# A change to a kernel

A Trainium2 kernel in raw Bass. Each change is traced through the code before it is run; then its result is given, and at the end why.

## The inputs

From the reference program:

~~~python
kernel_name = 'mk_xattn_seq_d1_seqx_r8_5d478d'
_drawn_inputs = setup_inputs
def setup_inputs(seed: int=0):
    np.random.seed(seed)
    _w = jnp.asarray
    def _rec_inputs():
        import jax
        import jax.numpy as jnp
        _rk = jax.random.key(seed)
        x = -0.0002928 + 1 * jax.random.normal(jax.random.fold_in(_rk, 1), (1, 1024, 128), jnp.float32)
        _lenS = 1024 - jax.random.randint(jax.random.fold_in(_rk, 7), (1,), 0, max(1, 1024 // 4) + 1, jnp.int32)
        _lenS2 = 6404 - jax.random.randint(jax.random.fold_in(_rk, 8), (1,), 0, max(1, 6404 // 4) + 1, jnp.int32)
        _ctx_1024P = jax.random.normal(jax.random.fold_in(_rk, 11), (1, 16, 128), jnp.float32)
        _ctx_1024c = jax.random.dirichlet(jax.random.fold_in(_rk, 511), 0.3 * jnp.ones((16,), jnp.float32), (1, 6404))
        _ctx_1024t = jnp.einsum('bsk,bkd->bsd', _ctx_1024c, _ctx_1024P)
        _ctx_1024t = _ctx_1024t * jax.lax.rsqrt(jnp.mean(jnp.square(_ctx_1024t)) + 1e-12) * 0.953939
        ctx_1024 = -1.39393e-06 + 0.999914 * (_ctx_1024t + 0.3 * jax.random.normal(jax.random.fold_in(_rk, 611), (1, 6404, 128), jnp.float32))
        return (x, ctx_1024)
    x, ctx_1024 = _rec_inputs()
    def _L0_xattn_setup():
        import jax, jax.numpy as jnp
        import numpy as np
        N_HEADS, D_MODEL, D_K, D_V = (16, 128, 64, 64)
        B, S = (2, 256)
        key = jax.random.key(seed)
        k = jax.random.split(key, 7)
        s = 1.0 / np.sqrt(D_MODEL)
        return {'input_Q': jax.random.normal(k[0], (B, S, D_MODEL), jnp.float32), 'input_K': jax.random.normal(k[1], (B, S, D_MODEL), jnp.float32), 'input_V': jax.random.normal(k[2], (B, S, D_MODEL), jnp.float32), 'W_Q': jax.random.normal(k[3], (D_MODEL, N_HEADS * D_K), jnp.float32) * s, 'W_K': jax.random.normal(k[4], (D_MODEL, N_HEADS * D_K), jnp.float32) * s, 'W_V': jax.random.normal(k[5], (D_MODEL, N_HEADS * D_V), jnp.float32) * s, 'W_O': jax.random.normal(k[6], (N_HEADS * D_V, D_MODEL), jnp.float32) * s}
    _L0_xattn_all = _L0_xattn_setup()
    _L0_xattn_in = {k: v for k, v in _L0_xattn_all.items() if k in ('W_Q', 'W_K', 'W_V', 'W_O')}
    del _L0_xattn_all
    return {'x': x, 'ctx_1024': ctx_1024, 'L0_xattn_W_Q': _L0_xattn_in['W_Q'], 'L0_xattn_W_K': _L0_xattn_in['W_K'], 'L0_xattn_W_V': _L0_xattn_in['W_V'], 'L0_xattn_W_O': _L0_xattn_in['W_O']}
def setup_inputs(seed=0):
    import zlib
    import numpy as np
    out = dict(_drawn_inputs(seed))
    spreads = {}
    factors = {}
    for name, (base, spread) in spreads.items():
        noise = np.random.default_rng([zlib.crc32(name.encode()), seed]).standard_normal(out[name].shape)
        drawn = base * np.exp(spread * noise) if base else spread * noise
        out[name] = jnp.asarray(drawn.astype(out[name].dtype))
    for name, factor in factors.items():
        out[name] = (out[name] * factor).astype(out[name].dtype)
    return out
~~~

## The kernel

This version passes the check below. Parts that the changes do not touch are left out, as marked.

~~~python
import concourse.bass as bass
from concourse import mybir
from contextlib import ExitStack
F32 = mybir.dt.float32
I32 = mybir.dt.int32
ALU = mybir.AluOpType
ACT = mybir.ActivationFunctionType
AX = mybir.AxisListType
def cross_attention_kernel(nc: bass.Bass, xT: bass.AP, x: bass.AP, ctxT: bass.AP, w_q: bass.AP,
                           w_k: bass.AP, w_v: bass.AP, w_o: bass.AP, out: bass.AP):
    D, NQ = xT.shape
    NK = ctxT.shape[1]
    HD = w_q.shape[1]
    DH = 64
    PAIRS = HD // (2 * DH)
    SCALE = float(DH) ** -0.5
    P = 128
    QH = 512
    NQH = NQ // QH
    QT = NQ // P
    PASSES = PAIRS * NQH
# ... lines 22 to 28 stand in the diff
    LEFT_STEP, LEFT_EXP_STEP = 40, 27
    LEFT_WORK = {15: "kl", 17: "vl", 19: "wt", 21: "gl", 23: "sl", 25: "vw"}
    BLOCK = 4
    BK = BLOCK * P
    FULL_BLOCKS = NK // BK
    TAIL_KEYS = NK - FULL_BLOCKS * BK
    TAIL_CHUNKS = CHUNKS - FULL_BLOCKS * BLOCK
    TAIL_COLS = TAIL_CHUNKS * P
    BLOCKS = FULL_BLOCKS + 1
    KEY_COLS = CHUNKS * P
    TAIL_AT = FULL_BLOCKS * BK
    AHEAD = 2
    RING = 4
# ... lines 42 to 44 left out
    SQ = 32
    QUADS = P // SQ
    SQUARES = 2 * QH // SQ
# ... lines 48 to 58 stand in the diff
            return (LEFT_WORK[c], 0, 0)
        if h == 0:
            if t == 0 and c in (0, 1, 7):
                return {0: ("k", 0, 1), 1: ("v", 0, 1), 7: ("q", 0, 1)}[c]
            at = c - 2 if t == 0 else c
            if at >= 0 and at % 4 == 0 and at // 4 + 2 < BLOCKS:
                return ("k", pair, at // 4 + 2)
            if at >= 2 and at % 4 == 2 and at // 4 + 2 < BLOCKS:
                return ("v", pair, at // 4 + 2)
        elif pair + 1 < PAIRS and c in (0, 36, 38, 40, 42, 44):
            n = (0, 36, 38, 40, 42, 44).index(c)
            return (("q", "q", "k", "v", "k", "v")[n], pair + 1, (0, 1, 0, 0, 1, 1)[n])
        return None
# ... lines 72 to 78 stand in the diff
    with ctx:
        def sb(name, shape, dt=F32):
            return ctx.enter_context(nc.sbuf_tensor(name, shape, dt))
        def pb(name, shape):
            return ctx.enter_context(nc.psum_tensor(name, shape, F32))
        def sem(name):
            return ctx.enter_context(nc.semaphore(name))
        xT_sb = sb("xT_sb", [P, NQ])
        x_sb = sb("x_sb", [P, QT, D])
        wo_sb = sb("wo_sb", [P, PAIRS, D])
        wq_sb = sb("wq_sb", [P, HD])
        wk_sb = sb("wk_sb", [P, HD])
# ... lines 91 to 97 stand in the diff
        o_a = sb("o_a", [P, QH])
        o_b = sb("o_b", [P, QH])
        inv_sum = sb("inv_sum", [P, QH])
# ... lines 101 to 108 left out
        v_wide = sb("v_wide", [P, PAIRS * (LEFT_ROWS + 2 * LEFT)])
        g_left = sb("g_left", [P, LEFT_ROWS])
        p_left = sb("p_left", [P, QH])
        vw_left = sb("vw_left", [P, 2, D])
        inv_left = sb("inv_left", [P, QH])
        left_rows = sb("left_rows", [LEFT, 2 * QH])
        limits = sb("limits", [P, 2, PASSES])
        attn = sb("attn", [P, PAIRS, NQ])
# ... lines 117 to 121 left out
        ones = sb("ones", [P, DH])
# ... lines 123 to 142 left out
        w_ps = pb("w_ps", [P, 2, QH])
        kq_ps, v_ps = w_ps[:, 0, :], w_ps[:, 1, :]
        y_ps = [s_ps[:, 0, 0:D], s_ps[:, 0, QH:QH + D], s_ps[:, 1, 0:D], s_ps[:, 1, QH:QH + D],
# ... lines 146 to 150 left out
        first_w_loaded = {kind: sem(f"first_w{kind}_loaded") for kind in "kqv"}
# ... lines 152 to 156 left out
        work_ready = sem("work_ready")
        scores_ready = sem("scores_ready")
        probs_ready = sem("probs_ready")
        sums_done = sem("sums_done")
        pv_done = sem("pv_done")
# ... lines 162 to 168 stand in the diff
        quad_rows_loaded = sem("quad_rows_loaded")
        rows_summed = sem("rows_summed")
        inv_rows_ready = sem("inv_rows_ready")
        inv_lines_ready = sem("inv_lines_ready")
        inv_written = sem("inv_written")
        inv_loaded = sem("inv_loaded")
        limits_done = sem("limits_done")
        left_zeroed = sem("left_zeroed")
        v_left_ready = sem("v_left_ready")
        left_ready = sem("left_ready")
# ... lines 179 to 184 stand in the diff
        y_done = sem("y_done")
        y_taken = sem("y_taken")
# ... lines 187 to 209 left out
        g_vp_ready = sem("g_vp_ready")
        g_pv_done = sem("g_pv_done")
# ... lines 212 to 221 stand in the diff
            return v_wide[part(head), :].rearrange("p (n m) -> p n m", n=PAIRS)[:, :, head * LEFT:(head + 1) * LEFT]
        def banks_of(found):
            if found == FIRST[0]:
                return [s_ps[:, 1, 0:QH], s_ps[:, 1, 0:QH]]
            if found in (FIRST[1], FIRST[3]):
                return [o_ps[:, 0, :], o_ps[:, 1, :]]
            return [w_ps[:, 0, :], w_ps[:, 1, :]]
        def first_key(found):
            return P if found == FIRST[2] else 0
        def pieces_of(found):
            one, two = banks_of(found)
            if found == FIRST[0]:
                return one[part(0), 0:P], k_all[part(0), 0:P], two[part(1), 0:P], k_all[part(1), 0:P]
            w = QH // 2
            return one[:, 0:w], q_sb[:, 0, 0:w], two[:, 0:w], q_sb[:, 0, w:QH]
        def target_of(found):
            kind, at, b = found
            if kind == "a":
# ... lines 240 to 252 stand in the diff
        G_TAKES = G_BLOCKS + CHUNKS
        def g_loops(eng, per_pair, per_tile, per_head):
            with eng.Fori(0, PAIRS) as pair:
                per_pair(pair)
                with eng.Fori(0, QT) as t:
                    per_tile(pair, t)
                    for head in range(2):
                        per_head(pair, t, head, 2 * QT * pair + 2 * t + head)
# ... lines 261 to 274 left out
        def _(sp):
# ... lines 276 to 279 left out
            sp.dma_start(ctx_all[:, 0:P], ctxT[:, 0:P]).then_inc(chunk_loaded, 16)
            sp.dma_start(ctx_all[:, P:BK], ctxT[:, P:BK]).then_inc(ctx_loaded[0], 16)
            sp.dma_start(wv_sb[:, 0:2 * DH], w_v[:, 0:2 * DH]).then_inc(first_w_loaded["v"], 16)
            load_ctx(1)
            sp.dma_start(xT_sb[:, QH:NQ], xT[:, QH:NQ]).then_inc(x_loaded[1], 16)
            for b in range(2, BLOCKS):
                load_ctx(b)
            for w_sb, w in ((wq_sb, w_q), (wk_sb, w_k), (wv_sb, w_v)):
                sp.dma_start(w_sb[:, 2 * DH:HD], w[:, 2 * DH:HD]).then_inc(rest_w_loaded, 16)
            sp.dma_start(x_sb[:, :, :], x.rearrange("(t p) d -> p t d", p=P)).then_inc(xres_loaded, 16)
            sp.dma_start(wo_sb[:, :, :], w_o.rearrange("(t p) d -> p t d", p=P)).then_inc(xres_loaded, 16)
            def load_left(t):
                pair, h = t // 2, t % 2
                if t == 0:
                    sp.wait_ge(left_ready, 1)
                else:
                    sp.wait_ge(left_added, t)
                for head in range(2):
# ... lines 298 to 305 stand in the diff
                sp.wait_ge(inv_lines_ready, t + 1)
                sp.dma_start(inv_dram[t, :].rearrange("(j a) -> j a", a=SQ), inv_lines[:, :]).then_inc(inv_written, 16)
                sp.wait_ge(inv_written, 16 * (t + 1))
                if t > 0:
                    sp.wait_ge(norm_done, t)
                for head in range(2):
                    sp.dma_start(inv_sum[part(head), :], inv_dram[t, head * QH:(head + 1) * QH]
                                 .partition_broadcast(DH)).then_inc(inv_loaded, 16)
# ... lines 314 to 321 stand in the diff
                    sp.wait_ge(g_taken, G_TAKES * 2 * QT * pair + 1)
                    for n, w in enumerate((w_q, w_k, w_v)):
                        sp.dma_start(g_w[:, n, :], w[:, bass.ds(pair * 2 * DH, 2 * DH)]).then_inc(g_w_loaded, 16)
                def load_blocks(pair, t, head, n):
                    for taken, step in ((0, 1), (G_BLOCKS, BLOCK)):
                        with sp.Fori(0, FULL_BLOCKS) as b:
                            sp.wait_ge(g_taken, G_TAKES * n + b * step + taken + 1)
                            sp.dma_start(ctx_all[:, 0:BK], ctxT[:, bass.ds(b * BK, BK)]).then_inc(g_ctx_loaded, 16)
                g_loops(sp, load_weights, g_nothing, load_blocks)
            def store(turn, groups):
                for n in groups:
                    sp.wait_ge(ln_done, QT * turn + 2 * n + 2)
                    sp.dma_start(out_t[:, 2 * n:2 * n + 2, :], y[:, 2 * n:2 * n + 2, :]).then_inc(stored, 16)
            def general_and_store():
                general()
                store(1, range(QT // 2))
                sp.wait_ge(stored, 2 * 16 * (QT // 2))
# ... lines 339 to 342 left out
            sp.wait_ge(stored, 16 * (QT // 2))
            if_general(sp, chosen, general_and_store)
        @block.gpsimd
        def _(pool):
            nc.gpsimd.memset(ctx_all[:, NK:KEY_COLS], 0.0).then_inc(consts_ready, 1)
            nc.gpsimd.memset(ones[:, :], 1.0).then_inc(consts_ready, 1)
            nc.gpsimd.memset(identity[:, :], 0.0).then_inc(identity_ready, 1)
            pool.wait_ge(identity_ready, 1)
            nc.gpsimd.affine_select(out=identity[:, :], in_=identity[:, :], compare_op=ALU.not_equal, fill=1.0,
# ... lines 352 to 358 stand in the diff
                pool.wait_ge(o_b_ready, t + 1)
                nc.gpsimd.tensor_tensor(out=o_b[:, :], in0=o_a[:, :], in1=o_b[:, :], op=ALU.add).then_inc(o_added, 1)
                pool.wait_ge(o_added, t + 1)
# ... lines 362 to 370 stand in the diff
            def scores(u):
                t, c = place(u)
# ... lines 373 to 375 left out
                if u == 0:
                    pe.wait_ge(work_ready, COUNT["q", 0, 0])
                    pe.wait_ge(first_copied, COUNT["q", 0, 0])
                if c == 0 and u > 0:
                    pe.wait_ge(work_ready, COUNT["q", pair, h])
                if u == 1:
                    pe.wait_ge(work_ready, COUNT["k", 0, 0])
                if u > 0 and c % BLOCK == 0 and h == 0:
                    pe.wait_ge(work_ready, COUNT["k", pair, c // BLOCK])
                for half in range(2):
                    for head in range(2):
                        last = nc.tensor.matmul(s_ps[part(half), u % 2, head * QH:(head + 1) * QH],
                                                k_all[part(head), c * P + half * DH:c * P + (half + 1) * DH],
                                                q_sb[part(head), pair % 2, h * QH:(h + 1) * QH], start=True, stop=True)
                last.then_inc(scores_ready, 1)
            def product(u):
# ... lines 392 to 395 left out
                if c % BLOCK == 0 and t % 2 == 0:
                    pe.wait_ge(work_ready, COUNT["v", t // 2, c // BLOCK])
                pe.wait_ge(probs_ready, u + 1)
                for rows in range(2):
# ... lines 400 to 406 stand in the diff
                banks = banks_of(found)
                if kind == "a":
                    pe.wait_ge(first_w_loaded["k"], 16)
                    pe.wait_ge(chunk_loaded, 16)
                    nc.tensor.matmul(banks[0][:, 0:P], wk_sb[:, 0:P], ctx_all[:, 0:P],
                                     start=True, stop=True).then_inc(work_done, 1)
                    return
                if found in WHOLE:
                    pe.wait_ge(first_w_loaded["q"], 16)
                    pe.wait_ge(x_loaded[0], 16)
                    for n in range(2):
                        last = nc.tensor.matmul(banks[n][:, 0:QH // 2], wq_sb[:, 0:P],
                                                xT_sb[:, n * (QH // 2):(n + 1) * (QH // 2)], start=True, stop=True)
                    last.then_inc(work_done, 1)
                    return
                if found == FIRST[3]:
                    pe.wait_ge(first_copied, COUNT["q", 0, 0])
                    pe.wait_ge(work_ready, COUNT["q", 0, 0])
                if found not in FIRST:
                    pe.wait_ge(work_ready, COUNT[found] - 1)
                if kind in "kqv":
                    if at == 0:
                        pe.wait_ge(first_w_loaded[kind], 16)
                    else:
                        pe.wait_ge(rest_w_loaded, 48)
                if kind in "kv" and at == 0:
                    pe.wait_ge(ctx_loaded[b], 16)
                    if b == FULL_BLOCKS:
# ... lines 435 to 444 stand in the diff
                                last = nc.tensor.matmul(banks[rows][part(half), m * P:(m + 1) * P],
                                                        ctx_all[part(rows), at_key:at_key + DH],
                                                        wv_sb[part(rows), at * P:(at + 1) * P], start=True, stop=True)
                    last.then_inc(work_done, 1)
                    return
                for rows in range(2):
# ... lines 451 to 463 stand in the diff
            def left_work(found):
                kind = found[0]
                pe.wait_ge(work_ready, COUNT[found] - 1)
                pe.wait_ge(rest_w_loaded, 48)
                if kind in ("kl", "vl"):
                    pe.wait_ge(ctx_loaded[FULL_BLOCKS], 16)
                    w_sb = wk_sb if kind == "kl" else wv_sb
                    for pair in range(PAIRS):
                        for rows in range(2):
                            for head in range(2):
                                at = pair * P + head * DH
                                last = nc.tensor.matmul(w_ps[part(head), rows, pair * LEFT:(pair + 1) * LEFT],
                                                        w_sb[part(rows), at:at + DH], ctx_all[part(rows), LEFT_AT:NK],
                                                        start=True, stop=True)
                elif kind == "wt":
                    pe.wait_ge(identity_ready, 2)
                    for pair in range(PAIRS):
                        for rows in range(2):
                            for head in range(2):
                                at = pair * P + head * DH
                                last = nc.tensor.matmul(w_ps[part(head), rows, pair * DH:(pair + 1) * DH],
                                                        wq_sb[part(rows), at:at + DH], identity[part(rows), part(rows)],
                                                        start=True, stop=True)
                elif kind == "gl":
                    for pair in range(PAIRS):
                        for head in range(2):
                            for half in range(2):
                                last = nc.tensor.matmul(w_ps[part(half), head, pair * LEFT:(pair + 1) * LEFT],
# ... lines 492 to 494 left out
                elif kind == "sl":
                    for h in range(NQH):
                        pe.wait_ge(x_loaded[h], 16)
                    for rows in range(2):
                        for h in range(NQH):
                            last = nc.tensor.matmul(w_ps[part(h), rows, :], g_left[part(rows), :],
                                                    xT_sb[part(rows), h * QH:(h + 1) * QH], start=True, stop=True)
                else:
                    pe.wait_ge(xres_loaded, 32)
# ... lines 504 to 514 stand in the diff
            for _ in range(WARM_UP):
                nc.tensor.matmul(s_ps[0:DH, 0, 0:QH // 2], ones[:, :], o_a[:, 0:QH // 2], start=True, stop=True)
            for found in FIRST[:3]:
                work(found)
            scores(0)
            work(FIRST[3])
            scores(1)
            for u in range(UNITS):
                if u + AHEAD < UNITS:
                    scores(u + AHEAD)
                found = work_at(*place(u))
                if found is not None and found[0] in LEFT_WORK.values():
                    left_work(found)
# ... lines 528 to 559 stand in the diff
                    pe.wait_ge(g_w_loaded, 48 * pair + 48)
                    pe.wait_ge(g_taken, G_TAKES * 2 * QT * pair + G_TAKES * 2 * t + 1)
                    nc.tensor.matmul(kq_ps[:, 0:P], g_w[:, 0, :], xT_sb[:, bass.ds(t * P, P)],
                                     start=True, stop=True).then_inc(g_q_done, 1)
                def head_of_tile(pair, t, head, n):
                    rows = slice(head * DH, (head + 1) * DH)
                    def block_scores(b, slot):
                        if slot != TAIL_SLOT:
                            pe.wait_ge(g_ctx_loaded, n * (32 * FULL_BLOCKS) + b * 16 + 16)
                        pe.wait_ge(g_q_ready, QT * pair + t + 1)
                        pe.wait_ge(g_taken, G_TAKES * n + b + 1)
                        cols, at = (TAIL_COLS, TAIL_AT) if slot == TAIL_SLOT else (BK, 0)
# ... lines 572 to 577 left out
                    def block_product(b, slot):
                        if slot != TAIL_SLOT:
                            pe.wait_ge(g_ctx_loaded, n * (32 * FULL_BLOCKS) + b * 16 + (16 * FULL_BLOCKS + 16))
                        for m in range(G_CHUNKS_TAIL if slot == TAIL_SLOT else BLOCK):
# ... lines 582 to 584 left out
                            nc.tensor.matmul(v_ps[:, 0:2 * DH], ctx_all[:, cols:cols + P], g_w[:, 2, :],
# ... lines 586 to 588 left out
                            nc.tensor.matmul(o_ps[rows, 0, 0:P], g_v[:, rows], g_pT[:, :],
                                             start=True, stop=True).then_inc(g_pv_done, 1)
                    g_blocks(pe, block_product)
# ... lines 592 to 598 stand in the diff
            def exps(u):
                if u >= RING:
                    act.wait_ge(pv_done, u - RING + 1)
                    act.wait_ge(sums_done, u - RING + 1)
                act.wait_ge(scores_ready, u + 1)
                nc.scalar.activation(probs[:, u % RING, :], s_ps[:, u % 2, :], ACT.Exp, scale=SCALE).then_inc(probs_ready, 1)
            def copy_first(found):
                mine, target, _, _ = pieces_of(found)
                act.wait_ge(work_done, COUNT[found])
                nc.scalar.activation(target, mine, ACT.Copy).then_inc(first_copied, 1)
            act.dma_start(wq_sb[:, 0:2 * DH], w_q[:, 0:2 * DH]).then_inc(first_w_loaded["q"], 16)
            act.dma_start(xT_sb[:, 0:QH], xT[:, 0:QH]).then_inc(x_loaded[0], 16)
# ... lines 611 to 614 left out
            for u in range(UNITS):
                t, c = place(u)
                if u + AHEAD < UNITS:
                    exps(u + AHEAD)
# ... lines 619 to 625 stand in the diff
                    nc.scalar.activation(o_a[:, :], o_ps[:, 0, :], ACT.Copy).then_inc(o_a_ready, 1)
            def general():
                def head_of_tile(pair, t, head, n):
                    def copy_k(b, slot):
                        cols = TAIL_COLS if slot == TAIL_SLOT else BK
# ... lines 631 to 636 left out
                    def copy_vp(b, slot):
                        for m in range(G_CHUNKS_TAIL if slot == TAIL_SLOT else BLOCK):
                            act.wait_ge(g_vp_done, CHUNKS * n + BLOCK * b + m + 1)
# ... lines 640 to 643 left out
            def roots(turn):
                for n in range(QT // 2):
                    act.wait_ge(inv_var_ready, QT // 2 * turn + n + 1)
# ... lines 647 to 652 left out
            nc.scalar.activation(rstd[:, 0:1], ones[:, 0:1], ACT.Sqrt).then_inc(table_loaded, 1)
# ... lines 654 to 657 left out
        def _(dve):
            nc.vector.memset(o_a[:, :], 0.0).then_inc(zeros_ready, 1)
            nc.vector.memset(limits[:, :, :], 1.0).then_inc(limits_set, 1)
            dve.wait_ge(limits_set, 1)
            def add_banks(target, banks):
# ... lines 663 to 670 stand in the diff
                    nc.vector.tensor_copy(target, mine).then_inc(work_ready, 1)
                    return
                banks = o_ps if found == FIRST[3] else w_ps
# ... lines 674 to 689 stand in the diff
                nc.vector.tensor_tensor(out=sums[0:LEFT, t % 2, :], in0=sums[0:LEFT, t % 2, :], in1=left_rows[:, :],
                                        op=ALU.add).then_inc(left_added, 1)
            def take_left(found):
                kind = found[0]
                dve.wait_ge(work_done, COUNT[found])
                if kind == "kl":
                    last = add_banks(k_left[:, :], w_ps[:, :, 0:PAIRS * LEFT])
# ... lines 697 to 703 stand in the diff
                elif kind == "wt":
                    for n in range(2):
                        last = nc.vector.tensor_copy(wq_turned[:, :, part(n)],
                                                     w_ps[:, n, :].rearrange("p (n d) -> p n d", d=DH))
                elif kind == "gl":
                    for n in range(2):
                        last = nc.vector.tensor_copy(spread(g_left[:, :], n),
                                                     w_ps[:, n, 0:PAIRS * LEFT].rearrange("p (n k) -> p n k", k=LEFT))
# ... lines 712 to 718 stand in the diff
            def turn_sums(t):
                dve.wait_ge(left_added, t + 1)
                dve.wait_ge(sums_done, FULL_CHUNKS * (t + 1))
                nc.vector.transpose(sums_turned[:, :, :].rearrange("p j k -> p (j k)"), sums[:, t % 2, :]).then_inc(turned, 1)
            def fold_sums(t):
                if t > 0:
                    dve.wait_ge(quad_rows_loaded, 16 * QUADS * t)
                dve.wait_ge(turned, t + 1)
                nc.vector.tensor_reduce(out=quad_sums[:, :], in_=sums_turned[:, :, :], axis=AX.X,
                                        op=ALU.add).then_inc(quad_sums_ready, 1)
            def invert_rows(t):
                dve.wait_ge(quad_rows_loaded, 16 * QUADS * (t + 1))
                if t > 0:
                    dve.wait_ge(inv_written, 16 * t)
                nc.vector.tensor_reduce(out=inv_rows[:, :], in_=quad_rows[:, :, :].rearrange("a i j -> a j i"), axis=AX.X,
                                        op=ALU.add).then_inc(rows_summed, 1)
                dve.wait_ge(rows_summed, t + 1)
                nc.vector.reciprocal(inv_rows[:, :], inv_rows[:, :]).then_inc(inv_rows_ready, 1)
                dve.wait_ge(inv_rows_ready, t + 1)
                nc.vector.transpose(inv_lines[:, :], inv_rows[:, :]).then_inc(inv_lines_ready, 1)
                for n in range(2):
                    nc.vector.tensor_reduce(out=limits[0:SQ, n, t:t + 1], in_=inv_rows[:, :], axis=AX.X,
                                            op=(ALU.add, ALU.min)[n]).then_inc(limits_done, 1)
            for found in FIRST:
                take(found)
            for u in range(AHEAD):
# ... lines 745 to 751 stand in the diff
                    nc.vector.tensor_copy(o_b[:, :], o_ps[:, 1, :]).then_inc(o_b_ready, 1)
                found = work_at(t, c)
                if found is not None and found[0] in LEFT_WORK.values():
                    take_left(found)
                elif found is not None:
# ... lines 757 to 763 stand in the diff
                if t > 0 and c == FOLD_STEP:
                    fold_sums(t - 1)
                if t > 0 and c == INV_STEP:
                    invert_rows(t - 1)
            last = PASSES - 1
# ... lines 769 to 781 stand in the diff
                    before = STEPS * (QT // 2 * turn + n)
                    tiles = (2 * n, 2 * n + 1)
                    for t in tiles:
                        dve.wait_ge(y_done, QT * turn + t + 1)
                        nc.vector.tensor_tensor(out=y[:, t, :], in0=y_ps[t], in1=x_sb[:, t, :],
                                                op=ALU.add).then_inc(y_taken, 1)
                    for t in tiles:
                        dve.wait_ge(y_taken, QT * turn + t + 1)
                        nc.vector.bn_stats(stats[:, t, :], y[:, t, :]).then_inc(ln_step, 1)
                    for m, t in enumerate(tiles):
                        dve.wait_ge(ln_step, before + m + 1)
                        nc.vector.bn_aggr(mean_var[:, t, :], stats[:, t, :]).then_inc(ln_step, 1)
                    dve.wait_ge(ln_step, before + 4)
                    ts = slice(2 * n, 2 * n + 2)
                    nc.vector.tensor_scalar(out=inv_var[:, ts], in0=mean_var[:, ts, 1], scalar1=EPS, scalar2=None,
                                            op0=ALU.add).then_inc(ln_step, 1)
                    dve.wait_ge(ln_step, before + 5)
                    nc.vector.reciprocal(inv_var[:, ts], inv_var[:, ts]).then_inc(inv_var_ready, 1)
                    dve.wait_ge(rstd_ready, QT // 2 * turn + n + 1)
                    for t in tiles:
                        nc.vector.tensor_scalar(out=y[:, t, :], in0=y[:, t, :], scalar1=mean_var[:, t, 0:1],
# ... lines 803 to 812 stand in the diff
                                        op=extreme).then_inc(range_step, 1)
            dve.wait_ge(range_step, 2)
            for n, (bound, within) in enumerate(((1 / SUM_LEAST, ALU.is_lt), (1 / SUM_MOST, ALU.is_ge))):
                nc.vector.tensor_scalar(out=in_range[:, n:n + 1], in0=extremes[:, n:n + 1], scalar1=bound, scalar2=None,
                                        op0=within).then_inc(range_step, 1)
# ... lines 818 to 827 stand in the diff
                nc.vector.memset(g_row[:, NK:KEY_COLS], 0.0)
                def queries(pair, t):
                    dve.wait_ge(g_q_done, QT * pair + t + 1)
                    nc.vector.tensor_copy(g_q[:, :], kq_ps[:, 0:P]).then_inc(g_q_ready, 1)
                def head_of_tile(pair, t, head, n):
                    rows = slice(head * DH, (head + 1) * DH)
                    def take_scores(b, slot):
                        cols = TAIL_KEYS if slot == TAIL_SLOT else BK
                        dve.wait_ge(g_s_done, G_BLOCKS * n + b + 1)
                        nc.vector.tensor_copy(g_row[:, bass.ds(b * BK, cols)], s_ps[:, 0, 0:cols]).then_inc(g_taken, 1)
# ... lines 838 to 842 left out
                    nc.vector.tensor_scalar(out=g_bias[:, :], in0=g_max[:, :], scalar1=-SCALE, scalar2=None,
                                            op0=ALU.mult).then_inc(g_row_step, 1)
# ... lines 845 to 891 left out
~~~

## The check

Each version is built for the chip and then run in the instruction-level simulator with its race detector on. The run must end, and the outputs must be finite and agree with the reference within bounds. A version can fail by a data race, a semaphore race, a deadlock, NaN or inf, wrong values, a read of memory that it has not written, or a refusal by the build. The simulator fills memory that was never written with NaN and refuses most reads of bytes that still belong to an earlier tile.

## Change 1, to the kernel above

~~~diff
--- before.py
+++ after.py
@@ -22,7 +22,7 @@
     CHUNKS = -(-NK // P)
     LAST_KEYS = NK - (CHUNKS - 1) * P
     FULL_CHUNKS = NK // P
-    UNITS = PASSES * FULL_CHUNKS + 1
+    UNITS = PASSES * FULL_CHUNKS
     LEFT = LAST_KEYS
     LEFT_AT = FULL_CHUNKS * P
     LEFT_ROWS = 2 * PAIRS * LEFT
@@ -48,11 +48,8 @@
     TURN_STEP, FOLD_STEP, INV_STEP = 2, 4, 9
     assert NQH == 2 and BLOCKS == 13 and TAIL_CHUNKS == 3 and QT == 8
     assert CHUNKS == FULL_CHUNKS + 1 and LEFT_ROWS == DH
-    def chunks_of(t):
-        return CHUNKS if t == PASSES - 1 else FULL_CHUNKS
     def place(u):
-        t = min(u // FULL_CHUNKS, PASSES - 1)
-        return t, u - t * FULL_CHUNKS
+        return u // FULL_CHUNKS, u % FULL_CHUNKS
     def work_at(t, c):
         pair, h = t // 2, t % 2
         if t == 0 and c in LEFT_WORK:
@@ -72,7 +69,7 @@
     FIRST = [("a", 0, 0), ("q", 0, 0), ("k", 0, 0), ("v", 0, 0)]
     WHOLE = FIRST[:2]
     COUNT = {}
-    for found in FIRST + [work_at(t, c) for t in range(PASSES) for c in range(CHUNKS)] + [("d", PASSES - 1, 0)]:
+    for found in FIRST + [work_at(t, c) for t in range(PASSES) for c in range(CHUNKS)]:
         if found is not None:
             COUNT[found] = len(COUNT) + 1
     ctx = ExitStack()
@@ -91,7 +88,7 @@
         wv_sb = sb("wv_sb", [P, HD])
         ctx_all = sb("ctx_all", [P, KEY_COLS])
         k_all = sb("k_all", [P, KEY_COLS])
-        v_all = sb("v_all", [P, CHUNKS, 2 * DH])
+        v_all = sb("v_all", [P, FULL_CHUNKS, 2 * DH])
         q_sb = sb("q_sb", [P, 2, NQ])
         probs = sb("probs", [P, RING, 2 * QH])
         sums = sb("sums", [P, 2, 2 * QH])
@@ -162,7 +159,6 @@
         o_a_ready = sem("o_a_ready")
         o_b_ready = sem("o_b_ready")
         o_added = sem("o_added")
-        inv_ready = sem("inv_ready")
         limits_set = sem("limits_set")
         turned = sem("turned")
         quad_sums_ready = sem("quad_sums_ready")
@@ -179,6 +175,7 @@
         left_loaded = sem("left_loaded")
         left_added = sem("left_added")
         inv_left_loaded = sem("inv_left_loaded")
+        last_inv_left_loaded = sem("last_inv_left_loaded")
         left_norm_done = sem("left_norm_done")
         norm_done = sem("norm_done")
         last_norm_done = sem("last_norm_done")
@@ -212,10 +209,8 @@
         g_attn_done = sem("g_attn_done")
         def part(n):
             return slice(n * DH, (n + 1) * DH)
-        def cols_in(b, pair):
-            if b < FULL_BLOCKS:
-                return BK
-            return TAIL_COLS if pair == PAIRS - 1 else LEFT_AT - TAIL_AT
+        def cols_in(b):
+            return BK if b < FULL_BLOCKS else LEFT_AT - TAIL_AT
         def spread(buf, head):
             return buf.rearrange("p (n h k) -> p n h k", h=2, k=LEFT)[:, :, head, :]
         def spread_wide(head):
@@ -240,13 +235,12 @@
                 return k_all[:, 0:P], P
             if kind == "k":
                 skip = first_key(found)
-                return k_all[:, b * BK + skip:b * BK + cols_in(b, at)], cols_in(b, at) - skip
+                return k_all[:, b * BK + skip:b * BK + cols_in(b)], cols_in(b) - skip
             if kind == "v":
-                n = cols_in(b, at) // P
-                return v_all[:, b * BLOCK:b * BLOCK + n, :].rearrange("p n d -> p (n d)"), cols_in(b, at)
+                n = cols_in(b) // P
+                return v_all[:, b * BLOCK:b * BLOCK + n, :].rearrange("p n d -> p (n d)"), cols_in(b)
             if kind == "q":
                 return q_sb[:, at % 2, b * QH:(b + 1) * QH], QH
-            return inv_sum[:, :], QH
         G_CHUNKS_TAIL = TAIL_CHUNKS
         TAIL_SLOT = FULL_BLOCKS
         G_BLOCKS = BLOCKS
@@ -298,8 +292,8 @@
                     row = h * DH + (2 * pair + head) * LEFT
                     sp.dma_start(left_rows[:, head * QH:(head + 1) * QH], p_left[row:row + LEFT, :]).then_inc(left_loaded, 16)
             load_left(0)
-            sp.wait_ge(left_zeroed, 3)
-            for t in range(PASSES - 1):
+            sp.wait_ge(left_zeroed, 2)
+            for t in range(PASSES):
                 sp.wait_ge(quad_sums_ready, t + 1)
                 for i in range(QUADS):
                     sp.dma_start(quad_rows[:, i, :], quad_sums[i * SQ:(i + 1) * SQ, :]).then_inc(quad_rows_loaded, 16)
@@ -314,8 +308,8 @@
                 for head in range(2):
                     row = t % 2 * DH + (t // 2 * 2 + head) * LEFT
                     sp.dma_start(inv_left[row:row + LEFT, :], inv_dram[t, head * QH:(head + 1) * QH]
-                                 .partition_broadcast(LEFT)).then_inc(inv_left_loaded, 16)
-                if t + 1 < PASSES - 1:
+                                 .partition_broadcast(LEFT)).then_inc(inv_left_loaded if t < PASSES - 1 else last_inv_left_loaded, 16)
+                if t + 1 < PASSES:
                     load_left(t + 1)
             def general():
                 def load_weights(pair):
@@ -352,7 +346,6 @@
                                     base=0, pattern=[[-1, P]], channel_multiplier=1).then_inc(identity_ready, 1)
             nc.gpsimd.memset(v_wide[:, :], 0.0).then_inc(left_zeroed, 1)
             nc.gpsimd.memset(vw_left[:, :, :], 0.0).then_inc(left_zeroed, 1)
-            nc.gpsimd.memset(inv_left[:, :], 1.0).then_inc(left_zeroed, 1)
             for t in range(PASSES - 1):
                 pair, h = t // 2, t % 2
                 pool.wait_ge(o_a_ready, t + 1)
@@ -362,9 +355,9 @@
                 pool.wait_ge(inv_loaded, 32 * (t + 1))
                 nc.gpsimd.tensor_tensor(out=attn[:, pair, h * QH:(h + 1) * QH], in0=o_b[:, :], in1=inv_sum[:, :],
                                         op=ALU.mult).then_inc(norm_done, 1)
-            pool.wait_ge(left_loaded, 32 * (PASSES - 1))
+            pool.wait_ge(left_loaded, 32 * PASSES)
             pool.wait_ge(inv_left_loaded, 32 * (PASSES - 1))
-            nc.gpsimd.tensor_tensor(out=p_left[:, :], in0=p_left[:, :], in1=inv_left[:, :],
+            nc.gpsimd.tensor_tensor(out=p_left[part(0), :], in0=p_left[part(0), :], in1=inv_left[part(0), :],
                                     op=ALU.mult).then_inc(left_norm_done, 1)
         @block.tensor
         def _(pe):
@@ -400,7 +393,7 @@
                     for head in range(2):
                         last = nc.tensor.matmul(o_ps[part(head), rows, :], v_all[part(rows), c, part(head)],
                                                 probs[part(rows), u % RING, head * QH:(head + 1) * QH],
-                                                start=(c == 0), stop=(c == chunks_of(t) - 1))
+                                                start=(c == 0), stop=(c == FULL_CHUNKS - 1))
                 last.then_inc(pv_done, 1)
             def work(found):
                 kind, at, b = found
@@ -435,10 +428,8 @@
                         pe.wait_ge(consts_ready, 2)
                 if kind == "q" and at == 0:
                     pe.wait_ge(x_loaded[b], 16)
-                if kind == "d":
-                    pe.wait_ge(sums_done, UNITS)
                 if kind == "v":
-                    for m in range(cols_in(b, at) // P):
+                    for m in range(cols_in(b) // P):
                         for rows in range(2):
                             for half in range(2):
                                 at_key = b * BK + m * P + half * DH
@@ -451,13 +442,10 @@
                     for head in range(2):
                         if kind == "k":
                             weights = wk_sb[part(rows), at * P + head * DH:at * P + (head + 1) * DH]
-                            moving = ctx_all[part(rows), b * BK + first_key(found):b * BK + cols_in(b, at)]
-                        elif kind == "q":
+                            moving = ctx_all[part(rows), b * BK + first_key(found):b * BK + cols_in(b)]
+                        else:
                             weights = wq_sb[part(rows), at * P + head * DH:at * P + (head + 1) * DH]
                             moving = xT_sb[part(rows), b * QH:(b + 1) * QH]
-                        else:
-                            weights = ones[part(rows), :]
-                            moving = sums[part(rows), at % 2, head * QH:(head + 1) * QH]
                         n = target_of(found)[1]
                         last = nc.tensor.matmul(banks[rows][part(head), 0:n], weights, moving, start=True, stop=True)
                 last.then_inc(work_done, 1)
@@ -504,11 +492,10 @@
                     for pair in range(PAIRS):
                         for rows in range(2):
                             for h in range(NQH):
-                                if 2 * pair + h < PASSES - 1:
-                                    last = nc.tensor.matmul(w_ps[part(h), rows, 0:D],
-                                                            v_wide[part(rows), pair * LEFT_ROWS:(pair + 1) * LEFT_ROWS],
-                                                            wo_sb[part(rows), pair, :], start=(pair == 0),
-                                                            stop=(2 * (pair + 1) + h >= PASSES - 1))
+                                last = nc.tensor.matmul(w_ps[part(h), rows, 0:D],
+                                                        v_wide[part(rows), pair * LEFT_ROWS:(pair + 1) * LEFT_ROWS],
+                                                        wo_sb[part(rows), pair, :], start=(pair == 0),
+                                                        stop=(pair == PAIRS - 1))
                 last.then_inc(work_done, 1)
             pe.wait_ge(consts_ready, 2)
             pe.wait_ge(zeros_ready, 1)
@@ -528,32 +515,31 @@
                 elif found is not None:
                     work(found)
                 product(u)
-            work(("d", PASSES - 1, 0))
-            def project_output(t, pairs, left=True):
+            def project_output(t, pairs, left):
                 for pair in pairs:
+                    if left and pair == PAIRS - 1:
+                        h, at = t // (QT // 2), t % (QT // 2) * P
+                        nc.tensor.matmul(y_ps[t], p_left[:, at:at + P], vw_left[:, h, :], start=False, stop=False)
                     last = nc.tensor.matmul(y_ps[t], attn[:, pair, t * P:(t + 1) * P], wo_sb[:, pair, :],
                                             start=(pair == 0), stop=(pair == PAIRS - 1))
-                    if pair == 0 and left:
-                        h, at = t // (QT // 2), t % (QT // 2) * P
-                        nc.tensor.matmul(y_ps[t], p_left[:, at:at + P], vw_left[:, h, :], start=False, stop=False)
                 return last
             pe.wait_ge(xres_loaded, 32)
             pe.wait_ge(norm_done, PASSES - 1)
             pe.wait_ge(left_norm_done, 1)
             pe.wait_ge(probs_ready, UNITS)
             for t in range(QT // 2):
-                project_output(t, range(PAIRS)).then_inc(y_done, 1)
+                project_output(t, range(PAIRS), True).then_inc(y_done, 1)
             pe.wait_ge(o_added, PASSES)
-            project_output(4, range(PAIRS - 1))
+            for t in (4, 5, 6):
+                project_output(t, range(PAIRS - 1), False)
             pe.wait_ge(last_norm_done, 1)
-            project_output(4, [PAIRS - 1]).then_inc(y_done, 1)
-            project_output(5, range(PAIRS)).then_inc(y_done, 1)
-            pe.wait_ge(work_ready, COUNT["d", PASSES - 1, 0])
-            project_output(6, range(PAIRS)).then_inc(y_done, 1)
+            pe.wait_ge(left_norm_done, 2)
+            for t in (4, 5, 6):
+                project_output(t, [PAIRS - 1], True).then_inc(y_done, 1)
             pe.wait_ge(y_taken, 2)
             pe.wait_ge(exact_ready, 1)
             nc.tensor.matmul(s_ps[0:1, 0, 0:1], exact[:, :], ones[:, 0:1], start=True, stop=True).then_inc(exact_counted, 1)
-            project_output(7, range(PAIRS)).then_inc(y_done, 1)
+            project_output(7, range(PAIRS), True).then_inc(y_done, 1)
             def general():
                 pe.wait_ge(identity_ready, 2)
                 def queries(pair, t):
@@ -592,7 +578,7 @@
                 g_loops(pe, g_nothing, queries, head_of_tile)
                 pe.wait_ge(g_attn_done, 2 * QT * PAIRS)
                 for t in range(QT):
-                    project_output(t, range(PAIRS), left=False).then_inc(y_done, 1)
+                    project_output(t, range(PAIRS), False).then_inc(y_done, 1)
             if_general(pe, load_choice(pe), general)
         @block.scalar
         def _(act):
@@ -619,7 +605,7 @@
                 if t == 0 and c == LEFT_EXP_STEP:
                     act.wait_ge(work_ready, COUNT["sl", 0, 0])
                     nc.scalar.activation(p_left[:, :], p_left[:, :], ACT.Exp, scale=SCALE).then_inc(left_ready, 1)
-                if c == chunks_of(t) - 1:
+                if c == FULL_CHUNKS - 1:
                     act.wait_ge(pv_done, u + 1)
                     if t > 0:
                         act.wait_ge(norm_done, t)
@@ -663,8 +649,6 @@
                 return nc.vector.tensor_reduce(out=target, in_=banks.rearrange("p r n -> p n r"), axis=AX.X, op=ALU.add)
             def take(found):
                 target, n = target_of(found)
-                if found[0] == "d":
-                    dve.wait_ge(norm_done, found[1])
                 dve.wait_ge(work_done, COUNT[found])
                 if found in WHOLE:
                     _, _, mine, target = pieces_of(found)
@@ -674,16 +658,15 @@
                 add_banks(target, banks[:, :, 0:n]).then_inc(work_ready, 1)
             def add_sums(u):
                 t, c = place(u)
-                rows = LAST_KEYS if c == FULL_CHUNKS else P
                 dve.wait_ge(probs_ready, u + 1)
                 if c == 0:
                     nc.vector.tensor_copy(sums[:, t % 2, :], probs[:, u % RING, :]).then_inc(sums_done, 1)
                 else:
                     dve.wait_ge(sums_done, u)
-                    if t < PASSES - 1 and c == LEFT_STEP + AHEAD + 1:
+                    if c == LEFT_STEP + AHEAD + 1:
                         dve.wait_ge(left_added, t + 1)
-                    nc.vector.tensor_tensor(out=sums[0:rows, t % 2, :], in0=sums[0:rows, t % 2, :],
-                                            in1=probs[0:rows, u % RING, :], op=ALU.add).then_inc(sums_done, 1)
+                    nc.vector.tensor_tensor(out=sums[:, t % 2, :], in0=sums[:, t % 2, :],
+                                            in1=probs[:, u % RING, :], op=ALU.add).then_inc(sums_done, 1)
             def add_left(t):
                 dve.wait_ge(left_loaded, 32 * (t + 1))
                 dve.wait_ge(sums_done, FULL_CHUNKS * t + LEFT_STEP + AHEAD + 1)
@@ -697,7 +680,7 @@
                 elif kind == "vl":
                     add_banks(v_left[:, :], w_ps[:, :, 0:PAIRS * LEFT]).then_inc(v_left_ready, 1)
                     dve.wait_ge(v_left_ready, 1)
-                    dve.wait_ge(left_zeroed, 3)
+                    dve.wait_ge(left_zeroed, 2)
                     for head in range(2):
                         last = nc.vector.tensor_copy(spread_wide(head),
                                                      v_left[part(head), :].rearrange("p (n k) -> p n k", k=LEFT))
@@ -712,7 +695,7 @@
                 elif kind == "sl":
                     last = add_banks(p_left[:, :], w_ps[:, :, :])
                 else:
-                    dve.wait_ge(left_zeroed, 3)
+                    dve.wait_ge(left_zeroed, 2)
                     for h in range(NQH):
                         last = add_banks(vw_left[part(h), h, :], w_ps[part(h), :, 0:D])
                 last.then_inc(work_ready, 1)
@@ -745,7 +728,7 @@
                 add_sums(u)
             for u in range(UNITS):
                 t, c = place(u)
-                if c == chunks_of(t) - 1 and t < PASSES - 1:
+                if c == FULL_CHUNKS - 1 and t < PASSES - 1:
                     dve.wait_ge(pv_done, u + 1)
                     if t > 0:
                         dve.wait_ge(norm_done, t)
@@ -757,7 +740,7 @@
                     take(found)
                 if u + AHEAD < UNITS:
                     add_sums(u + AHEAD)
-                if t < PASSES - 1 and c == LEFT_STEP:
+                if c == LEFT_STEP:
                     add_left(t)
                 if t > 0 and c == TURN_STEP:
                     turn_sums(t - 1)
@@ -769,13 +752,9 @@
             dve.wait_ge(o_a_ready, PASSES)
             dve.wait_ge(pv_done, UNITS)
             nc.vector.tensor_tensor(out=o_a[:, :], in0=o_a[:, :], in1=o_ps[:, 1, :], op=ALU.add).then_inc(o_added, 1)
-            take(("d", last, 0))
-            dve.wait_ge(work_ready, COUNT["d", last, 0])
-            nc.vector.reciprocal(inv_sum[:, :], inv_sum[:, :]).then_inc(inv_ready, 1)
-            dve.wait_ge(o_added, PASSES)
-            dve.wait_ge(inv_ready, 1)
-            nc.vector.tensor_tensor(out=attn[:, PAIRS - 1, QH:NQ], in0=o_a[:, :], in1=inv_sum[:, :],
-                                    op=ALU.mult).then_inc(last_norm_done, 1)
+            turn_sums(last)
+            fold_sums(last)
+            invert_rows(last)
             def layer_norm(turn, groups):
                 STEPS = 5
                 for n in groups:
@@ -803,10 +782,7 @@
                                                 scalar2=rstd[:, t:t + 1], op0=ALU.subtract,
                                                 op1=ALU.mult).then_inc(ln_done, 1)
             dve.wait_ge(xres_loaded, 32)
-            layer_norm(0, (0, 1))
-            for n in range(2):
-                nc.vector.tensor_reduce(out=limits[:, n, last:PASSES], in_=inv_sum[:, :], axis=AX.X,
-                                        op=(ALU.add, ALU.min)[n]).then_inc(limits_done, 1)
+            layer_norm(0, (0,))
             dve.wait_ge(limits_done, 2 * PASSES)
             for n, extreme in enumerate((ALU.add, ALU.min)):
                 nc.vector.tensor_reduce(out=extremes[:, n:n + 1], in_=limits[:, n, :], axis=AX.X,
@@ -818,10 +794,20 @@
             dve.wait_ge(range_step, 4)
             nc.vector.tensor_tensor(out=exact[:, :], in0=in_range[:, 0:1], in1=in_range[:, 1:2],
                                     op=ALU.mult).then_inc(exact_ready, 1)
+            layer_norm(0, (1,))
+            dve.wait_ge(o_added, PASSES)
+            dve.wait_ge(inv_loaded, 32 * PASSES)
+            nc.vector.tensor_tensor(out=attn[:, PAIRS - 1, QH:NQ], in0=o_a[:, :], in1=inv_sum[:, :],
+                                    op=ALU.mult).then_inc(last_norm_done, 1)
+            dve.wait_ge(y_done, QT // 2)
+            dve.wait_ge(last_inv_left_loaded, 32)
+            nc.vector.tensor_tensor(out=p_left[part(1), :], in0=p_left[part(1), :], in1=inv_left[part(1), :],
+                                    op=ALU.mult).then_inc(left_norm_done, 1)
+            layer_norm(0, (2,))
             dve.wait_ge(exact_counted, 1)
             nc.vector.tensor_scalar(out=use_general[:, :], in0=s_ps[0:1, 0, 0:1], scalar1=P - 0.5, scalar2=None,
                                     op0=ALU.is_lt).then_inc(choice_ready, 1)
-            layer_norm(0, (2, 3))
+            layer_norm(0, (3,))
             def general():
                 dve.wait_ge(norm_done, PASSES - 1)
                 dve.sem_inc(g_taken, 1)
~~~

### Trace

**Step 1. Inventory, in the diff's order.**
- UNITS 801 → 800. `chunks_of` and the clamp in `place` go. COUNT loses "d". `v_all` shrinks to 50 chunks.
- Semaphore `inv_ready` out, `last_inv_left_loaded` in. `cols_in` loses `pair`. `target_of` and `work` lose "d".
- SP: `left_zeroed` 2; passes 0..15 through quad_rows, inv_lines, inv_dram, inv_sum, inv_left, left_rows.
- Pool: `inv_left` memset gone; waits `left_loaded` 512; multiplies only `p_left[part(0)]`.
- PE: stop at c 49; "vw" for all 16 passes; `project_output` reordered; new wait `left_norm_done` 2.
- ACT: last-chunk condition.
- DVE: full-row sums, `add_left(15)`, turn/fold/invert of pass 15, range test earlier, late multiplies of attn and `p_left[part(1)]`.

**Step 2. Indices.** NK=6404, CHUNKS=51, FULL_CHUNKS=50, LEFT=4, LEFT_AT=6400, TAIL_AT=6144, PASSES=16. `place(0)`=(0,0), `place(400)`=(8,0), `place(799)`=(15,49). Block 12 has 256 columns: `k_all` 6144..6399 and `v_all` chunks 48, 49, inside 50. COUNT still scans c=50, where `work_at` yields None (50//4+2=14). The last pair-7 v work is at c=42. Closed.

**Step 3. Is the left part of pass 15 complete?** `left_work` computes kl, vl, gl and sl for all 8 pairs. `spread_wide` puts pair n at column 72n+4·head; inside the 64-wide slice at 64n that is 8n+4·head, the p_left row order. "vw" sums pairs 0..7 for each h, start at pair 0 and stop at 7. The two h write partitions 0-63 and 64-127, different quadrants; `rows` picks different banks. So no group's start clears another's bits.

**Step 4. `add_left(15)`.** At u=790 (c=40), `add_sums(792)` has run, so `sums_done`=793; the wait is 50·15+43=793. `left_loaded` 512 needs `load_left(15)`, issued after SP's t=14 body. That body needs `inv_lines_ready` 15 (DVE at t=15, c=9) and `norm_done` 14, neither behind c=40. It also waits `left_added` 15, which protects left_rows. `add_sums` at c=43 waits `left_added` 16. No cycle.

**Step 5. Turn, fold, invert for 15.** `turn_sums` waits `left_added` 16 and `sums_done` 800. Fold waits `quad_rows_loaded` 960, `turned` 16. Invert waits 1024 on `quad_rows_loaded`; SP's new iteration supplies the last 64 after `quad_sums_ready` 16. Could those increments meet an earlier wait? They are issued only after fold(15), and DVE has passed 960 by then. `inv_written` 240 protects inv_lines. `limits_done` reaches 2·16=32 from invert alone. `limits[32:, :, 15]` keeps the memset 1.0; for those rows the sum is 16 and the minimum 1. SUM_LEAST and SUM_MOST are in left-out lines; a failed range test would only choose the general path.

**Step 6. inv_sum and inv_dram.** SP at t=15 waits `norm_done` 15, so pool's last read of inv_sum is over before overwriting, and pool's `inv_loaded` 480 wait cannot be filled by pass 15. DVE waits `inv_loaded` 512 before the attn multiply. The inv_dram declaration is in left-out lines, so whether row 15 exists is not shown.

**Step 7. inv_left without its memset.** Rows are t%2·64 + (t//2·2+head)·4: even passes fill 0..63, odd fill 64..127, four at a time. Pool reads part(0) after `inv_left_loaded` 480, all of t=0..14. Pass 15 writes rows 120..127, outside that read. All bytes are written before being read.

**Step 8. DVE reads inv_left part(1), waiting only on the last pair of DMAs.** `dve.wait_ge(last_inv_left_loaded, 32)` covers t=15. Who covers t=1,3,..13? Completion between DMAs is not ordered, as the Trainium skill's DMA page states. The chain is pool's `inv_left_loaded` 480 → `left_norm_done` 1 → PE's wait → `y_done` 4 → DVE's `dve.wait_ge(y_done, QT // 2)`. That closes it.

**Step 9. p_left in place.** Readers: load_left DMAs (pool waits 512; DVE waited 512 in `add_left(15)`), then PE for y0..y3. Those matmuls read rows 64-127 too, against the zero rows of `vw_left[:,0,:]`; the values are finite exponentials. DVE rewrites them only after `y_done` 4. PE rereads after `left_norm_done` 2. Can DVE's increment satisfy PE's wait for 1? No: it comes after y_done 4, itself after that wait. Both DVE inputs start at partition 64 in SBUF; legal.

**Step 10. PSUM in the output.** s_ps, o_ps and w_ps fill the eight banks. s_ps gives y0..y3, one bank each; the rest of the y_ps list is left out. y0..3 follow `probs_ready` 800. y4..y6 open together after `o_added` 16, which follows ACT's read of o_ps[0] (`o_a_ready` 16), DVE's read of o_ps[1], and every w_ps take. If the list takes one remaining bank each, as the three-way interleave requires, no start clears a neighbour. The earlier "d" wait protected w_ps; its user is gone. The left matmul now precedes pair 7, after pair 0's start.

**Step 11. Tail for a deadlock.** DVE: o_a add, invert(15), norm group 0 (y_done 2), range test → `exact_ready`, group 1 (y_done 4), attn multiply, p_left multiply, group 2 (y_done 6), `exact_counted`, group 3. PE: y0..3, partial 4-6, `last_norm_done`, `left_norm_done` 2, y4..6, `y_taken` 2, `exact_ready`, exact matmul into y0's taken bank, y7. Each wait is fed by an earlier step. ln_step stays five per group. SP stores only after its t=15 loop, which needs nothing from stores.

**Step 12. Removed waits.** `norm_done` 15 guarded DVE's write to inv_sum; SP now holds it. `left_zeroed` has two increments, matching both thresholds. The old `inv_ready` wait is replaced by `inv_loaded` 512. SBUF shrinks and the semaphore count is equal.

**Step 13. Weighing.** No fault was found. The riskiest access is DVE's read of inv_left part(1), closed by `dve.wait_ge(y_done, QT // 2)` through pool's 480 wait. The unseen inv_dram shape and rest of y_ps remain residual risk. The version is expected to pass.

Verdict before the run: it passes the check (chance of passing: 87 in 100).

### Result

The version passed the check.

## Why change 1 passed

A near version failed with a semaphore race:

~~~text
SemaphoreRace: SP (I-328) increments semaphore 148:inv_left_loaded from 480 to 496 and is not ordered after Pool (I-600)'s wait for it >= 480, which can be met by SP (I-88) (incremented it to 16), SP (I-89) (incremented it to 32), SP (I-104) (incremented it to 48), SP (I-105) (incremented it to 64), SP (I-120) (incremented it to 80), SP (I-121) (incremented it to 96), SP (I-136) (incremented it to 112), SP (I-137) (incremented it to 128), SP (I-152) (incremented it to 144), SP (I-153) (incremented it to 160), SP (I-168) (incremented it to 176), SP (I-169) (incremented it to 192), SP (I-184) (incremented it to 208), SP (I-185) (incremented it to 224), SP (I-200) (incremented it to 240), SP (I [cut]
~~~

From that version to this one:

~~~diff
--- before.py
+++ after.py
@@ -176,4 +176,5 @@
         left_added = sem("left_added")
         inv_left_loaded = sem("inv_left_loaded")
+        last_inv_left_loaded = sem("last_inv_left_loaded")
         left_norm_done = sem("left_norm_done")
         norm_done = sem("norm_done")
@@ -308,5 +309,5 @@
                     row = t % 2 * DH + (t // 2 * 2 + head) * LEFT
                     sp.dma_start(inv_left[row:row + LEFT, :], inv_dram[t, head * QH:(head + 1) * QH]
-                                 .partition_broadcast(LEFT)).then_inc(inv_left_loaded, 16)
+                                 .partition_broadcast(LEFT)).then_inc(inv_left_loaded if t < PASSES - 1 else last_inv_left_loaded, 16)
                 if t + 1 < PASSES:
                     load_left(t + 1)
@@ -800,5 +801,5 @@
                                     op=ALU.mult).then_inc(last_norm_done, 1)
             dve.wait_ge(y_done, QT // 2)
-            dve.wait_ge(inv_left_loaded, 32 * PASSES)
+            dve.wait_ge(last_inv_left_loaded, 32)
             nc.vector.tensor_tensor(out=p_left[part(1), :], in0=p_left[part(1), :], in1=inv_left[part(1), :],
                                     op=ALU.mult).then_inc(left_norm_done, 1)
~~~

The easiest place to break is the semaphore that counts the `inv_left` DMAs. `Pool` waits `pool.wait_ge(inv_left_loaded, 32 * (PASSES - 1))`, that is 480, the sum of two DMAs of 16 for each of t=0..14. `SP` issues the t=15 pair after `sp.wait_ge(norm_done, t)` with t=15; `Pool` adds that increment before it reaches its 480 wait, so nothing orders the pair after the wait.

In the near version the pair counted on `inv_left_loaded`. The message names it: `SP (I-328)` goes "from 480 to 496" and "is not ordered after Pool (I-600)'s wait". The rule broken is the message's: an increment that a wait does not count must be ordered after that wait or after the increments that the wait counts, and the pair is ordered after neither. The Trainium skill's page on DMA bandwidth and descriptors gives the danger on the chip: DMAs in flight that share a semaphore can fill a count with early engine completions while an older transfer is still landing (not run here).

Here `last_inv_left_loaded` takes t=15, so exactly 480 can reach the old semaphore, and DVE waits 32 = 2 · 16 on the new one. The odd passes before 15 reach DVE through `Pool`'s 480 wait, `left_norm_done`, PE's first four outputs and `dve.wait_ge(y_done, QT // 2)`. The kernel before the change issued no t=15 `inv_left` DMAs at all.

The trace in hindsight. Step 8 decided the data side: it traced t=1..13 to DVE through `y_done` 4. Step 12 says "both thresholds" for `left_zeroed`, where the diff lowers three waits to 2 (one on SP, two on DVE). The semaphore side was left thin: step 6 tested whether pass 15 could fill `Pool`'s 480 on `inv_loaded`, but step 7 said only that `Pool` reads "after `inv_left_loaded` 480, all of t=0..14" and never stated that the separate name is what keeps t=15 out of that count. Steps 5, 6 and 10 leaned on left-out lines (the sum limits, the `inv_dram` shape, the rest of `y_ps`), and step 11 on partly unseen store lines; the pass shows only that none of them broke the simulator run. It does not show which path the range test chose, and it says nothing of the chip.

To carry over. When a loop of DMAs gains a pass beyond the total that another engine waits for, check whether its increment is ordered after that wait or after the increments that the wait counts; if it is ordered after neither, order it, let the wait count it too (as `Pool`'s `left_loaded` 512 does), or give it its own semaphore, and then check what covers the earlier DMAs for the reader that waits only on the new one.
